# A change to a kernel

A Trainium2 kernel in raw Bass. Each change is traced through the code before it is run; then its result is given, and at the end why.

## The inputs

From the reference program:

~~~python
kernel_name = 'mk_seq_postln_d1_jaxref_r4_90f761'
_drawn_inputs = setup_inputs
def setup_inputs(seed: int=0):
    np.random.seed(seed)
    _w = jnp.asarray
    def _L0_attn_setup():
        import jax, jax.numpy as jnp
        import numpy as np
        NUM_HEADS = 16
        ATT_WINDOW = 128
        GLOBAL_SIZE = 64
        key = jax.random.key(seed)
        ks = jax.random.split(key, 10)
        B, S, HID = (1, 512, 256)
        w = lambda k: jax.random.normal(k, (HID, HID), jnp.float32) * 0.02
        b = lambda k: jax.random.normal(k, (HID,), jnp.float32) * 0.02
        return {'x': jax.random.normal(ks[0], (B, S, HID), jnp.float32), 'wq': w(ks[1]), 'bq': b(ks[2]), 'wk': w(ks[3]), 'bk': b(ks[4]), 'wv': w(ks[5]), 'bv': b(ks[6]), 'wo': w(ks[7]), 'bo': b(ks[8])}
    _L0_attn_in = _L0_attn_setup()
    def _L0_ffn_setup():
        import jax, jax.numpy as jnp
        import numpy as np
        B, T, D, E, H = (8, 512, 256, 8, 64)
        LN_EPS = 1e-05
        key = jax.random.key(seed)
        ks = jax.random.split(key, 4)
        return {'x': jax.random.normal(ks[0], (B, T, D), dtype=jnp.float32), 'Wg': jax.random.normal(ks[1], (E, D), dtype=jnp.float32) * 0.02, 'ln_scale': jnp.ones((E, D), dtype=jnp.float32), 'ln_bias': jnp.zeros((E, D), dtype=jnp.float32), 'W1': jax.random.normal(ks[2], (E, D, H), dtype=jnp.float32) * 0.02, 'b1': jnp.zeros((E, H), dtype=jnp.float32), 'W2': jax.random.normal(ks[3], (E, H, D), dtype=jnp.float32) * 0.02, 'b2': jnp.zeros((E, D), dtype=jnp.float32)}
    _L0_ffn_in = _L0_ffn_setup()
    _d = {'L0_attn_x': _L0_attn_in['x'], 'L0_attn_wq': _L0_attn_in['wq'], 'L0_attn_bq': _L0_attn_in['bq'], 'L0_attn_wk': _L0_attn_in['wk'], 'L0_attn_bk': _L0_attn_in['bk'], 'L0_attn_wv': _L0_attn_in['wv'], 'L0_attn_bv': _L0_attn_in['bv'], 'L0_attn_wo': _L0_attn_in['wo'], 'L0_attn_bo': _L0_attn_in['bo'], 'L0_ffn_Wg': _L0_ffn_in['Wg'], 'L0_ffn_ln_scale': _L0_ffn_in['ln_scale'], 'L0_ffn_ln_bias': _L0_ffn_in['ln_bias'], 'L0_ffn_W1': _L0_ffn_in['W1'], 'L0_ffn_b1': _L0_ffn_in['b1'], 'L0_ffn_W2': _L0_ffn_in['W2'], 'L0_ffn_b2': _L0_ffn_in['b2']}
    _x0 = _d['L0_attn_x']
    _d['L0_attn_x'] = jax.random.normal(jax.random.fold_in(jax.random.key(seed), 1), (2, 2048, 256), dtype=_x0.dtype)
    del _x0
    return _d
def setup_inputs(seed=0):
    import zlib
    import numpy as np
    out = dict(_drawn_inputs(seed))
    spreads = {'L0_ffn_ln_scale': (1.0, 0.6),
     'L0_ffn_ln_bias': (0.0, 2.0),
     'L0_ffn_b1': (0.0, 0.8),
     'L0_ffn_b2': (0.0, 0.1)}
    factors = {'L0_attn_wq': 8.0,
     'L0_attn_bq': 8.0,
     'L0_attn_wk': 8.0,
     'L0_attn_bk': 40.745,
     'L0_attn_wv': 8.0,
     'L0_attn_bv': 4.929,
     'L0_attn_wo': 5.678,
     'L0_attn_bo': 5.328}
    for name, (base, spread) in spreads.items():
        noise = np.random.default_rng([zlib.crc32(name.encode()), seed]).standard_normal(out[name].shape)
        drawn = base * np.exp(spread * noise) if base else spread * noise
        out[name] = jnp.asarray(drawn.astype(out[name].dtype))
    for name, factor in factors.items():
        out[name] = (out[name] * factor).astype(out[name].dtype)
    return out
~~~

## The kernel

This version passes the check below. Parts that the changes do not touch are left out, as marked.

~~~python
import concourse.bass as bass
from concourse import mybir
from contextlib import ExitStack
def windowed_attention_then_top1_experts(
    nc: bass.Bass,
    x_dram: bass.AP,
    wq_dram: bass.AP,
    bq_dram: bass.AP,
    wk_dram: bass.AP,
    bk_dram: bass.AP,
    wv_dram: bass.AP,
    bv_dram: bass.AP,
# ... lines 13 to 22 left out
):
# ... lines 24 to 30 left out
    P = 128
    B, S, HID = x_dram.shape
    HEADS = 16
    DH = HID // HEADS
# ... lines 35 to 38 left out
    NW = B * S // WINDOW
    WPB = S // WINDOW
    KC = HID // P
    UNITS = 4
    HPU = HEADS // UNITS
    VP = 32
    VA = DH + 1
    NV = HEADS * VA
    EXW = NV + HEADS
    SCALE = float(DH) ** -0.5
# ... lines 49 to 62 left out
    with ctx:
        def sb(name, shape, dt=fp32):
            return ctx.enter_context(nc.sbuf_tensor(name, shape, dt))
        def sem(name):
            return ctx.enter_context(nc.semaphore(name))
        with ExitStack() as first:
            w_raw = first.enter_context(nc.sbuf_tensor("w_raw", [P, 4, KC, HID], fp32))
            shifted = first.enter_context(nc.sbuf_tensor("shifted", [P, UNITS, HPU * P], fp32))
            probs = first.enter_context(nc.sbuf_tensor("probs", [P, UNITS, HPU * P], fp32))
# ... lines 72 to 75 left out
        wT = sb("wT", [P, 4, KC, HID])
# ... lines 77 to 79 left out
        ident = sb("ident", [P, P])
# ... lines 81 to 89 left out
        zero_w = sb("zero_w", [P, P])
# ... lines 91 to 94 left out
        xgT = sb("xgT", [P, KC, P])
        qg = sb("qg", [P, KC, 2, P])
        kg = sb("kg", [P, KC, P])
        vg = sb("vg", [P, HEADS * VP])
        pg = sb("pg", [P, UNITS, HPU * P])
        mg_raw = sb("mg_raw", [P, HEADS])
        g_row = sb("g_row", [P, EXW])
        table = sb("table", [P, NW * EXW])
        xsum = sb("xsum", [P, B, WPB // 2 * HID])
        xsumT = sb("xsumT", [P, B, KC, P])
        v_all = sb("v_all", [P, B * NV])
# ... lines 106 to 110 left out
        pvT = sb("pvT_t", [P, 512])
# ... lines 112 to 116 left out
        rest = sb("rest_t", [P, 2, NV])
        gl = sb("gl_t", [P, NV])
        num = sb("num_t", [P, 2, NV])
# ... lines 120 to 134 left out
        vecT = sb("vecT", [P, KC, NVEC])
# ... lines 136 to 151 left out
        xhT = xsum[:, 0, :].rearrange("p (b c n) -> p b c n", b=2, c=KC)
# ... lines 153 to 155 left out
        hit = sb("hit", [P, TG, EXPERTS])
        onehot = sb("onehot", [P, TG, 3, EXPERTS], bf16)
        ohT = sb("ohT", [3 * EXPERTS, 2, GT], bf16)
        hT = xsum[:, 1, :].rearrange("p (f n) -> p f n", f=FC)
        hm = table[:, 0:4096].rearrange("p (b f n) -> p b f n", b=2, f=FC)
        ysum = table[:, 4096:6144].rearrange("p (b t n) -> p b t n", b=2, t=TG)
        ystat = sb("ystat", [P, 2, TG, 2])
        yrs = sb("yrs", [P, 2, TG])
        yout = table[:, 6144:8192].rearrange("p (b t n) -> p b t n", b=2, t=TG)
        yvar = sb("yvar", [P, TG])
        ytmp = sb("ytmp", [P, TG])
        scratch = nc.dram_tensor("global_sums", (P, EXW), fp32, kind="Internal").ap()
        ps = ctx.enter_context(nc.psum_tensor("ps", [P, 8, 512], fp32))
        ps_score = [ps[:, 0, :], ps[:, 1, :]]
        ps_dT = [ps[:, 2, :], ps[:, 3, :]]
        ps_xq = ps[:, 4, :]
# ... lines 172 to 177 stand in the diff
            return slice(32 * u, 32 * u + 32)
        def by_head(ap):
            return ap.rearrange("p (c u a) -> p u c a", c=KC, u=UNITS)
        def heads_of(u):
            return [(c, a, 8 * c + 2 * u + a) for c in range(KC) for a in range(2)]
        def keys(ap):
            return ap.rearrange("p (c a j) -> p c a j", c=KC, a=2)
        def wide(ap):
            return ap.rearrange("p (h e) -> p h e", e=VA)
        def padded(ap):
            return ap.rearrange("p (h e) -> p h e", e=VP)
        def row(ap, w, width):
            return ap[:, bass.ds(w * width, width)]
        def need(eng, s, count):
            if not isinstance(count, int) or count > 0:
                eng.wait_ge(s, count)
        ld_xg, ld_bo, ld_gate, ld_w1, ld_w2, ld_b = (
            sem(n) for n in ("ld_xg", "ld_bo", "ld_gate", "ld_w1", "ld_w2", "ld_b"))
        ld_w = [sem(f"ld_proj{i}") for i in range(4)]
        ld_x = [sem(f"ld_x{i}") for i in range(8)]
        pool_const = sem("pool_const")
        dve_const = sem("dve_const")
        consts_ready = sem("consts_ready")
        table_zero = sem("table_zero")
        wT_in_psum = sem("wT_in_psum")
        wqk_ready = sem("wqk_ready")
        wvo_ready = sem("wvo_ready")
        vecT_in_psum = sem("vecT_in_psum")
        vecT_ready = sem("vecT_ready")
        xgT_in_psum = sem("xgT_in_psum")
# ... lines 208 to 214 stand in the diff
        b1_in_psum = sem("b1_in_psum")
        gs_in_psum = sem("gs_in_psum")
        gs_scaled = sem("gs_scaled")
        gs_max = sem("gs_max")
        gs_shifted = sem("gs_shifted")
        gT_in_psum = sem("gT_in_psum")
        g_probs = sem("g_probs")
        g_pv = sem("g_pv")
        g_pvT_ready = sem("g_pvT_ready")
        g_sums_in_psum = sem("g_sums_in_psum")
        g_sums_ready = sem("g_sums_ready")
        g_stored = sem("g_stored")
        guards_in_table = sem("guards_in_table")
        sums_in_table = sem("sums_in_table")
        pool_step = sem("pool_step")
        xsumT_in_psum = sem("xsumT_in_psum")
        xsumT_ready = sem("xsumT_ready")
        vall_in_psum = sem("vall_in_psum")
        vall_ready = sem("vall_ready")
# ... lines 234 to 298 left out
        WQ, WK, WV, WO = range(4)
# ... lines 300 to 325 left out
        def _(sp):
# ... lines 327 to 350 left out
            sp.wait_ge(gs_max, 2 * UNITS)
            sp.dma_start(scratch[:, NV:EXW], g_row[:, NV:EXW]).then_inc(g_stored, 16)
            sp.wait_ge(g_stored, 16)
            sp.wait_ge(table_zero, 1)
            sp.dma_start(to_table[:, :, NV:EXW], by_window[:, :, NV:EXW]).then_inc(guards_in_table, 16)
            sp.wait_ge(g_sums_ready, 1)
            sp.dma_start(scratch[:, 0:NV], g_row[:, 0:NV]).then_inc(g_stored, 16)
            sp.wait_ge(g_stored, 32)
            sp.dma_start(to_table[:, :, 0:NV], by_window[:, :, 0:NV]).then_inc(sums_in_table, 16)
# ... lines 360 to 377 left out
        def _(pool):
            pool.memset(zeros16[:], 0.0).then_inc(pool_const, 1)
            pool.memset(ident[:], 0.0).then_inc(pool_const, 1)
# ... lines 381 to 383 left out
            for m in (ident, ident_b):
# ... lines 385 to 393 left out
            pool.memset(vg[:], 0.0).then_inc(pool_const, 1)
            pool.wait_ge(pool_const, 12)
            pool.memset(padded(va[:].rearrange("p b n -> p (b n)"))[:, :, DH:VA], 1.0).then_inc(pool_const, 1)
            pool.memset(padded(vg[:])[:, :, DH:VA], 1.0).then_inc(pool_const, 1)
            pool.memset(table[:], 0.0).then_inc(table_zero, 1)
            for b in range(B):
# ... lines 400 to 403 left out
                pool.tensor_tensor(xsum[:, b, 0:n], rows[:, base:base + n], rows[:, base + n:base + 2 * n],
                                   ALU.add).then_inc(pool_step, 1)
                k = 1
                while n > HID:
                    n //= 2
                    pool.wait_ge(pool_step, 4 * b + k)
                    done = pool.tensor_tensor(xsum[:, b, 0:n], xsum[:, b, 0:n], xsum[:, b, n:2 * n], ALU.add)
                    done.then_inc(pool_step, 1)
# ... lines 412 to 418 left out
            def step(t, p, steady=False):
# ... lines 420 to 426 left out
                if prev:
# ... lines 428 to 432 left out
                    r = wide(rest[:, 1 - p, :])
                    pool.tensor_tensor(r, r, e[:, 0:HEADS].unsqueeze(2).broadcast_to([P, HEADS, VA]),
                                       ALU.mult).then_inc(rest_step, 1)
                    pool.tensor_tensor(wide(gl[:]), wide(table[:, bass.ds((t - 1) * EXW, NV)]),
                                       e[:, HEADS:2 * HEADS].unsqueeze(2).broadcast_to([P, HEADS, VA]),
# ... lines 438 to 442 left out
                if pp:
                    if not steady and t == 2:
                        pool.wait_ge(out_bias_ready, 1)
# ... lines 446 to 453 left out
                if cur:
# ... lines 455 to 458 left out
                    pool.tensor_tensor(e_arg[:, p, HEADS:2 * HEADS], table[:, bass.ds(t * EXW + NV, HEADS)],
                                       guard[:, p, :], ALU.subtract).then_inc(e_arg_ready, 1)
                if prev:
                    need(pool, aT_in_psum, t - 2)
                    pool.wait_ge(rden_ready, t)
                    pool.tensor_tensor(attn[:, 1 - p, :].rearrange("p (h e) -> p h e", e=DH),
                                       wide(num[:, 1 - p, :])[:, :, 0:DH],
                                       rden[:, 1 - p, :].unsqueeze(2).broadcast_to([P, HEADS, DH]),
# ... lines 467 to 492 left out
        def _(act):
            for i, src in enumerate((wg_dram, ln_scale_dram, ln_bias_dram)):
                act.dma_start(vec_rows[EXPERTS * i:EXPERTS * (i + 1), :], src).then_inc(ld_gate, 16)
            for i, src in enumerate((bq_dram, bk_dram, bv_dram)):
                act.dma_start(vec_rows[3 * EXPERTS + i:3 * EXPERTS + i + 1, :],
                              src.rearrange("(a n) -> a n", a=1)).then_inc(ld_gate, 16)
            act.dma_start(b1_rows[:], b1_dram.rearrange("(c e) h -> c (e h)", e=EPC)).then_inc(ld_gate, 16)
            act.wait_ge(pool_const, 1)
            act.activation(e_val[:, 0, 0:HEADS], zeros16[:], ACT.Exp)
            def copy(dst, src):
                return act.activation(dst, src, ACT.Copy)
            act.wait_ge(xgT_in_psum, 1)
            copy(xgT[:].rearrange("p c n -> p (c n)"), ps[:, 5, 0:HID]).then_inc(xgT_ready, 1)
            act.wait_ge(vecT_in_psum, 1)
            copy(b1[:], ps[:, 4, KC * NVEC:KC * NVEC + FC])
            copy(vecT[:].rearrange("p c n -> p (c n)"), ps[:, 4, 0:KC * NVEC]).then_inc(vecT_ready, 1)
# ... lines 509 to 520 stand in the diff
                    act.activation(xh[:, j, :], row(rows, w, HID), ACT.Copy, scale=rs2[:, bass.ds(w, 1)]).then_inc(xh_ready, 1)
            def evacuate(n, p, pair, more):
                need(act, zT_in_psum, n - 1)
                need(act, low_ready, 2 * (n - 1))
                act.wait_ge(xhT_in_psum, 2 * n + pair + 1)
                act.activation(xhT[:, p, :, pair * 2 * P:(pair + 1) * 2 * P].rearrange("p c (t n) -> p t c n", t=2),
                               group_banks(n)[pair].rearrange("p (t c n) -> p t c n", t=2, c=KC), ACT.Copy).then_inc(xhT_ready, 1)
                if more:
                    scale_rows(n + 1, pair)
            def keep_logits(n):
                need(act, z_in_psum, n)
                act.wait_ge(zT_in_psum, n + 1)
                copy(zT[:], group_banks(n)[2][:, 0:P]).then_inc(zT_ready, 1)
            def keep_onehot(n, p):
                need(act, y_in_psum, 4 * (n - 1))
                act.wait_ge(ohT_in_psum, n + 1)
                act.activation(ohT[:, p, :], group_banks(n)[2][0:3 * EXPERTS, 2 * P:2 * P + GT // 2].bitcast(bf16),
                               ACT.Copy).then_inc(ohT_ready, 1)
            def step(t, p, steady=False):
                nxt, cur, prev, pp = (live(t + k, steady) for k in (1, 0, -1, -2))
                def exp(w, u):
# ... lines 542 to 544 left out
                    act.activation(probs[:, u, :], ps_dT[u % 2], ACT.Exp).then_inc(probs_ready, 1)
# ... lines 546 to 552 left out
                if nxt:
                    need(act, kv_in_psum, t)
                    act.wait_ge(xT_in_psum, t + 2)
                    copy(xT[:, 1 - p, :, :].rearrange("p c n -> p (c n)"), ps_xq[:, 0:HID]).then_inc(xT_ready, 1)
                if prev:
                    exp(t - 1, 3)
                if not steady and t == NW:
                    evacuate(0, 0, 1, True)
                if pp:
                    need(act, o_in_psum, t - 3)
                    act.wait_ge(aT_in_psum, t - 1)
                    copy(aT[:, p, :, :].rearrange("p c n -> p (c n)"), ps_rao[:, 0:HID]).then_inc(aT_ready, 1)
                if nxt:
                    need(act, scores_in_psum, 4 * t)
                    act.wait_ge(kv_in_psum, t + 2)
                    for c in range(KC):
                        last = act.activation(kT[:, 1 - p, c, :], ps_kv[:, c * P:(c + 1) * P], ACT.Identity,
                                              bias=bk_col[:, c:c + 1])
                    last.then_inc(k_ready, 1)
                if cur:
                    exp(t, 0)
                if prev:
# ... lines 575 to 580 stand in the diff
                    for k in kept:
                        act.wait_ge(k, 16 * (EARLY // 2))
                    act.wait_ge(ln_ready, 1)
                    for pair in range(2):
                        scale_rows(0, pair)
                if not steady and t == NW + 1:
                    keep_onehot(0, 0)
                if nxt:
                    need(act, pv_in_psum, 4 * t)
                    copy(padded(va[:, 1 - p, :])[:, :, 0:DH],
                         ps_kv[:, HID:2 * HID].rearrange("p (h e) -> p h e", e=DH)).then_inc(v_ready, 1)
                if cur:
                    exp(t, 1)
            step(-1, 1)
            for u in range(UNITS):
                act.wait_ge(gT_in_psum, u + 1)
# ... lines 597 to 611 stand in the diff
                for c in range(FC):
                    if cur:
                        need(act, hm_ready, 4 * n + c - 3)
                        act.wait_ge(h_in_psum, 4 * n + c + 1)
                        act.activation(hT[:, c, :], ps[:, c % 2, :], ACT.Gelu, bias=b1s[:, c:c + 1]).then_inc(h_ready, 1)
                    if nxt and c < 2:
                        evacuate(n + 1, 1 - p, c, live_group(n + 2, steady))
                    if nxt and c == 2:
                        keep_logits(n + 1)
                if nxt:
                    keep_onehot(n + 1, 1 - p)
                if not steady and n == 1:
                    for k in kept:
                        act.wait_ge(k, 16 * (NW // 2))
                    act.wait_ge(ln_ready, 2)
            act.wait_ge(ffn_w_ready, 1)
            expert_steps(act, step)
        @block.vector
        def _(dve):
# ... lines 631 to 636 left out
            dve.tensor_scalar(pbits[:, 0:1], pid[:], DH, None, ALU.bitwise_and)
# ... lines 638 to 644 left out
            link(dve.tensor_scalar(q_scale[:, 1, :], pvals[:, 0:1].broadcast_to([P, P]), float(DH), SCALE, ALU.is_equal, ALU.mult))
            for b in range(B):
# ... lines 647 to 650 left out
            for i in (WQ, WK):
                if i == WK:
                    link(dve.memset(zero_w[:], 1.0))
                    link(dve.scalar_tensor_tensor(zero_w[:, 0:P:STRIDE], zero_w[:, 0:P:STRIDE], is_glob[:],
                                                  zero_w[:, 0:P:STRIDE], ALU.subtract, ALU.mult))
                dve.wait_ge(wT_in_psum, i + 1)
                dve.tensor_copy(wT[:, i, :, :].rearrange("p c n -> p (c n)"), ps[:, i, :]).then_inc(wqk_ready, 1)
            dve.tensor_scalar(neg_zero_w[:], zero_w[:], -1.0, None, ALU.mult)
            dve.tensor_scalar(cut_cols[:].rearrange("p h g -> p (h g)"), is_glob[:].broadcast_to([P, HPU * GPW]), CUT, None, ALU.mult)
            for b in range(B):
                dve.tensor_scalar(wide(v_all[:, b * NV:(b + 1) * NV])[:, :, DH], is_glob[:].broadcast_to([P, HEADS]),
# ... lines 662 to 665 left out
            dve.wait_ge(vecT_ready, 1)
# ... lines 667 to 671 left out
            for c in range(KC):
                last = dve.scalar_tensor_tensor(qg[:, c, :, :], ps[:, 6, c * P:(c + 1) * P].unsqueeze(1).broadcast_to([P, 2, P]),
# ... lines 674 to 677 left out
            def scale(u):
                dve.wait_ge(gs_in_psum, u + 1)
                for b in range(B):
                    factor = g_factor[b * GLOBALS:(b + 1) * GLOBALS, b * GLOBALS:(b + 1) * GLOBALS]
                    last = dve.tensor_tensor(in_batch(b, dg[:, u, :]), in_batch(b, ps[:, u, :]),
                                             factor.unsqueeze(1).unsqueeze(1).broadcast_to([GLOBALS, KC, 2, GLOBALS]), ALU.mult)
                last.then_inc(gs_scaled, 1)
            def maximum(u):
                dve.wait_ge(gs_scaled, u + 1)
                for b in range(B):
# ... lines 688 to 690 left out
            def subtract(u):
                dve.wait_ge(gs_max, 2 * UNITS)
                for b in range(B):
                    last = dve.tensor_tensor(in_batch(b, dg[:, u, :]), in_batch(b, dg[:, u, :]),
                                             by_head(g_row[b * GLOBALS:(b + 1) * GLOBALS, NV:EXW])[:, u].unsqueeze(3)
# ... lines 696 to 709 left out
            def factors(first, end, k0, k1):
# ... lines 711 to 713 left out
                for k in range(k0, k1):
                    if k == 0:
                        dve.wait_ge(moments_ready, end)
                        last = dve.tensor_scalar(nx[:, part], var, EPS, None, ALU.add)
                    else:
                        dve.wait_ge(ln_step, (0 if first == 0 else FACTOR_STEPS - 1) + k)
                    if 1 <= k <= n:
                        last = newton_of(k - 1, nx[:, part], r, nt[:, part])
                    if k == n + 1:
                        last = dve.tensor_tensor(var1[:, part], r, r, ALU.mult)
                    if k == n + 2:
                        last = dve.tensor_tensor(var1[:, part], var1[:, part], var, ALU.mult)
                    if k == n + 3:
                        last = dve.tensor_scalar(var1[:, part], var1[:, part], EPS, None, ALU.add)
                    if n + 4 <= k < FACTOR_STEPS - 1:
                        last = newton_of(k - n - 4, var1[:, part], rs2[:, part], nt[:, part])
# ... lines 730 to 735 stand in the diff
                need(dve, low_ready, 2 * (n - 1))
                dve.wait_ge(xhT_ready, 2 * n + pair + 1)
                dve.tensor_copy(xh_part[0][:, p, :, half], xhT[:, p, :, half]).then_inc(high_ready, 1)
            ROUTE_STEPS = 5
            def route(k, n):
                z = group_banks(n)[2][:, P:2 * P].rearrange("p (t e) -> p t e", e=VP)[:, :, 0:EXPERTS]
                dve.wait_ge(z_in_psum, n + 1) if k == 0 else dve.wait_ge(route_step, 4 * n + k)
                if k == 0:
                    dve.tensor_reduce(zmax[:, 0, :], z, op=ALU.max, axis=AX.X).then_inc(route_step, 1)
                if k == 1:
                    dve.tensor_tensor(hit[:], z, zmax[:, 0, :].unsqueeze(2).broadcast_to([P, TG, EXPERTS]),
                                      ALU.is_equal).then_inc(route_step, 1)
                if k == 2:
                    dve.tensor_tensor(hit[:], hit[:], rank[:].unsqueeze(1).broadcast_to([P, TG, EXPERTS]),
                                      ALU.mult).then_inc(route_step, 1)
                if k == 3:
# ... lines 752 to 757 left out
            for u in range(UNITS):
                if u + 1 < UNITS:
                    scale(u + 1)
                maximum(u)
            dve.wait_ge(gs_max, UNITS)
            dve.tensor_scalar(g_row[:, NV:EXW], mg_raw[:], 0.0, None, ALU.max).then_inc(gs_max, UNITS)
            for u in range(UNITS):
                subtract(u)
            def step(t, p, steady=False):
# ... lines 767 to 771 left out
                def bound(u):
# ... lines 773 to 775 left out
                    dve.tensor_tensor(by_head(guard[:, p, :])[:, u], by_head(row_max[:, p, :])[:, u],
                                      by_head(table[:, bass.ds(t * EXW + NV, HEADS)])[:, u], ALU.max).then_inc(guard_ready, 1)
# ... lines 778 to 792 left out
                if cur:
# ... lines 794 to 796 left out
                    dve.tensor_tensor(rest[:, p, :], ps_rao[:, 0:NV], v_all[:, bass.ds(t // WPB * NV, NV)],
# ... lines 798 to 833 left out
                if prev:
# ... lines 835 to 839 left out
                    sums = ps_pv.rearrange("p (u c a e) -> p c u a e", u=UNITS, c=KC, a=2)
                    for c in range(KC):
                        half = slice(c * NV // KC, (c + 1) * NV // KC)
                        view = num[:, 1 - p, half].rearrange("p (u a e) -> p u a e", u=UNITS, a=2)
                        last = dve.tensor_tensor(view, sums[:, c, :, :, 0:VA],
                                                 rest[:, 1 - p, half].rearrange("p (u a e) -> p u a e", u=UNITS, a=2), ALU.add)
                    last.then_inc(num_ready, 1)
                elif pp:
                    dve.wait_ge(bn_ready, t - 1)
                if pp:
                    dve.bn_aggr(mean_var[:, p, :], bn6[:, 0, :]).then_inc(stats_ready, 1)
                if prev:
                    if pp:
                        dve.wait_ge(stats_ready, t - 1)
                    dve.wait_ge(num_ready, t)
                    dve.reciprocal(rden[:, 1 - p, :], wide(num[:, 1 - p, :])[:, :, DH]).then_inc(rden_ready, 1)
                elif pp:
# ... lines 857 to 862 stand in the diff
                    for k in range(ROUTE_STEPS):
                        route(k, 0)
            dve.wait_ge(ld_w1, 16 * KC)
            for c in range(KC):
                last = dve.tensor_tensor(w1s[:, c, :].rearrange("p (e h) -> p e h", h=EH), w1[:, c, :, :],
                                         vecT[:, c, EXPERTS:2 * EXPERTS].unsqueeze(2).broadcast_to([P, EXPERTS, EH]), ALU.mult)
            link(last)
            high, low = w1_part
            link(dve.tensor_copy(high[:], w1s[:]))
            dve.tensor_tensor(low[:], w1s[:], high[:].bitcast(fp32), ALU.subtract)
            step(-1, 1)
            dve.wait_ge(ld_b, 48)
            dve.tensor_scalar(b2_sel[:, 0:1], pvals[:, 1:2], 1.5, None, ALU.is_le)
            dve.tensor_scalar(b2_sel[:, 2:3], pvals[:, 1:2], 3.5, None, ALU.is_ge)
            link(dve.tensor_copy(b2_h[:, 0, :], b2_f[:]))
            link(dve.tensor_tensor(b2_t[:, 0, :], b2_f[:], b2_h[:, 0, :], ALU.subtract))
            link(dve.tensor_copy(b2_h[:, 1, :], b2_t[:, 0, :]))
            link(dve.tensor_tensor(b2_t[:, 1, :], b2_t[:, 0, :], b2_h[:, 1, :], ALU.subtract))
            link(dve.tensor_tensor(b2_sel[:, 1:2], b2_sel[:, 0:1], b2_sel[:, 2:3], ALU.add))
            link(dve.tensor_scalar(b2_sel[:, 1:2], b2_sel[:, 1:2], -1.0, 1.0, ALU.mult, ALU.add))
            rs = slice(0, 3 * EXPERTS)
# ... lines 884 to 897 stand in the diff
                dve.wait_ge(k, 16 * (EARLY // 2))
            dve.wait_ge(b1_in_psum, 1)
            for k in range(EPC):
                part = slice(k * EH, (k + 1) * EH)
                last = dve.tensor_tensor(b1s[part, :], ps[part, 0, k:EPC * FC:EPC], b1[part, :], ALU.add)
            last.then_inc(ffn_w_ready, 1)
            def step(n, p, steady=False):
                nxt, cur, prev, pp = (live_group(n + k, steady) for k in (1, 0, -1, -2))
                y = yrs[:, p, :]
                def newton(k):
                    at = NEWTON_STEPS * (n - 2)
                    if k == 0:
                        dve.wait_ge(ystat_ready, n - 1)
                        last = dve.tensor_scalar(yvar[:], ystat[:, p, :, 1], EPS, None, ALU.add)
                    else:
                        dve.wait_ge(y_newton, at + k)
# ... lines 914 to 922 left out
                def finish(j):
# ... lines 924 to 927 left out
                    dve.scalar_tensor_tensor(ysum[:, 1 - p, j, :], row(rows, w, HID), rs1[:, bass.ds(w, 1)],
                                             ps[:, 4 + j % 2, 0:HID], ALU.mult, ALU.add).then_inc(ysum_ready, 1)
# ... lines 930 to 932 left out
                for c in range(FC):
                    if cur:
# ... lines 935 to 937 left out
                        dve.tensor_tensor(hm[:, p, c, :], ps[:, 2 + c % 2, :], hT[:, c, :], ALU.mult).then_inc(hm_ready, 1)
# ... lines 939 to 969 left out
        def _(pe):
            mm = nc.tensor.matmul
            def product(out, lhsT, rhs):
                for c in range(KC):
                    last = mm(out, lhsT(c), rhs(c), start=(c == 0), stop=(c == KC - 1))
                return last
            pe.wait_ge(pool_const, 6)
            pe.wait_ge(ld_xg, 16)
            for c in range(KC):
                last = nc.tensor.transpose(ps[:, 5, c * P:(c + 1) * P], xg[:, c * P:(c + 1) * P], ident[:])
            last.then_inc(xgT_in_psum, 1)
            for i in range(4):
                pe.wait_ge(ld_w[i], 16)
                for oc in range(KC):
                    for ic in range(KC):
                        last = nc.tensor.transpose(ps[:, i, ic * HID + oc * P:ic * HID + (oc + 1) * P],
                                                   w_raw[:, i, oc, ic * P:(ic + 1) * P], ident[:])
                last.then_inc(wT_in_psum, 1)
            pe.wait_ge(ld_gate, 112)
            for c in range(KC):
                last = nc.tensor.transpose(ps[:, 4, c * NVEC:(c + 1) * NVEC],
                                           vec_rows[:, c * P:(c + 1) * P], ident[0:NVEC, 0:NVEC])
            last = nc.tensor.transpose(ps[:, 4, KC * NVEC:KC * NVEC + FC], b1_rows[:], ident[0:FC, 0:FC])
            last.then_inc(vecT_in_psum, 1)
            pe.wait_ge(xgT_ready, 1)
            pe.wait_ge(wqk_ready, 1)
            for o in range(KC):
                last = product(ps[:, 6, o * P:(o + 1) * P], lambda c: wT[:, WQ, c, o * P:(o + 1) * P], lambda c: xgT[:, c, :])
# ... lines 998 to 1006 stand in the diff
                mm(ps_rao[:, 0:NV], neg_zero_w[:], padded(va[:, 1 - p, :])[:, :, 0:VA], start=True, stop=True).then_inc(r_in_psum, 1)
            def turn_rows(n, pair):
                need(pe, xhT_ready, 2 * n + pair)
                pe.wait_ge(xh_ready, 4 * n + 2 * pair + 2)
                for j in range(2):
                    for k in range(KC):
                        last = nc.tensor.transpose(group_banks(n)[pair][:, (j * KC + k) * P:(j * KC + k + 1) * P],
                                                   xh[:, 2 * pair + j, k * P:(k + 1) * P], ident[:])
                last.then_inc(xhT_in_psum, 1)
            def logits(n, p):
                pe.wait_ge(xhT_ready, 2 * n + 2)
                need(pe, ohT_ready, n)
                for k in range(KC):
                    for j in range(TG):
                        last = mm(group_banks(n)[2][quad(j), 0:P], gate[:, k, :], xhT[:, p, k, j * P:(j + 1) * P],
                                  start=(k == 0), stop=(k == KC - 1), tile_position=(0, 32 * j))
                last.then_inc(zT_in_psum, 1)
            def turn_logits(n):
                pe.wait_ge(zT_ready, n + 1)
                nc.tensor.transpose(group_banks(n)[2][:, P:2 * P], zT[:], ident[:]).then_inc(z_in_psum, 1)
# ... lines 1027 to 1032 left out
            def step(t, p, steady=False):
                nxt, cur, prev, pp = (live(t + k, steady) for k in (1, 0, -1, -2))
                def scores(u):
# ... lines 1036 to 1040 left out
                    for i, (c, a, _) in enumerate(heads_of(u)):
                        last = mm(ps_score[u % 2][:, i * P:(i + 1) * P], qm[quad(u), p, c, a, :], kT[quad(u), p, c, :],
                                  start=True, stop=True)
                    last.then_inc(scores_in_psum, 1)
                def turn(w, u):
                    g = 4 * w + u
                    need(pe, probs_ready, g - 1)
                    pe.wait_ge(cut_ready, g + 1)
                    for i in range(HPU):
                        last = nc.tensor.transpose(ps_dT[u % 2][:, i * P:(i + 1) * P], shifted[:, u, i * P:(i + 1) * P], ident[:])
                    last.then_inc(dT_in_psum, 1)
                def weigh(w, u, pw):
                    pe.wait_ge(probs_ready, 4 * w + u + 1)
                    if u == 0:
                        need(pe, num_ready, w)
                    for i, (_, _, h) in enumerate(heads_of(u)):
                        last = mm(ps_pv[quad(i), u * P:(u + 1) * P], va[:, pw, h * VP:(h + 1) * VP],
                                  probs[:, u, i * P:(i + 1) * P], start=True, stop=True, tile_position=(0, 32 * i))
                    last.then_inc(pv_in_psum, 1)
                if cur:
                    scores(0)
                if prev:
                    turn(t - 1, 2)
# ... lines 1064 to 1070 stand in the diff
                    pe.wait_ge(xs_ready[1 - p], 16 * ((t + 1) // 2 + 1))
                    for c in range(KC):
                        last = nc.tensor.transpose(ps_xq[:, c * P:(c + 1) * P], xs[:, 1 - p, c * P:(c + 1) * P], ident[:])
                    last.then_inc(xT_in_psum, 1)
                if cur:
                    scores(1)
                if prev:
                    turn(t - 1, 3)
                    if not steady and t == NW:
                        turn_rows(0, 1)
                    weigh(t - 1, 1, 1 - p)
                if pp:
                    if cur:
                        pe.wait_ge(rest_ready, t + 1)
                    pe.wait_ge(attn_ready, t - 1)
                    for c in range(KC):
                        last = nc.tensor.transpose(ps_rao[:, c * P:(c + 1) * P], attn[:, p, c * P:(c + 1) * P], ident[:])
                    last.then_inc(aT_in_psum, 1)
                if not steady and t == NW + 1:
                    pe.wait_ge(ld_w1, 16 * KC)
                    for f in range(FC):
                        last = product(ps[:, 0, f * EPC:(f + 1) * EPC],
                                       lambda c: w1[:, c, f * EPC:(f + 1) * EPC, :].rearrange("p e h -> p (e h)"),
                                       lambda c: vecT[:, c, 2 * EXPERTS + f * EPC:2 * EXPERTS + (f + 1) * EPC])
                    last.then_inc(b1_in_psum, 1)
                    turn_onehot(0)
                if nxt:
                    pe.wait_ge(xT_ready, t + 2)
                    for o in range(KC):
                        last = product(ps_xq[:, HID + o * P:HID + (o + 1) * P], lambda c: wT[:, WQ, c, o * P:(o + 1) * P],
                                       lambda c: xT[:, 1 - p, c, :])
                    last.then_inc(q_in_psum, 1)
                    need(pe, v_ready, t + 1)
                    for o in range(KC):
                        product(ps_kv[:, o * P:(o + 1) * P], lambda c: wT[:, WK, c, o * P:(o + 1) * P],
                                lambda c: xT[:, 1 - p, c, :])
                    product(ps_kv[:, HID:2 * HID], lambda c: xT[:, 1 - p, c, :], lambda c: wT[:, WV, c, :]).then_inc(kv_in_psum, 1)
# ... lines 1108 to 1114 stand in the diff
                    weigh(t - 1, 3, 1 - p)
                if not steady and t == NW:
                    logits(0, 0)
                if pp:
                    pe.wait_ge(aT_ready, t - 1)
                    product(ps_rao[:, 0:HID], lambda c: aT[:, p, c, :], lambda c: wT[:, WO, c, :]).then_inc(o_in_psum, 1)
                if cur:
                    scores(3)
                    turn(t, 1)
                if prev:
                    pe.wait_ge(pvT_ready, t)
                    for i in range(UNITS):
                        last = nc.tensor.transpose(ps_pv[:, i * P:(i + 1) * P], pvT[:, i * P:(i + 1) * P], ident[:])
                    last.then_inc(sums_in_psum, 1)
                if not steady and t == NW:
# ... lines 1130 to 1135 stand in the diff
                for i, (c, a, _) in enumerate(heads_of(u)):
                    last = mm(ps[:, u, i * P:(i + 1) * P], qg[quad(u), c, a, :], kg[quad(u), c, :], start=True, stop=True)
                last.then_inc(gs_in_psum, 1)
            step(-1, 1)
            for u in range(UNITS):
                pe.wait_ge(gs_shifted, u + 1)
                for i in range(HPU):
                    last = nc.tensor.transpose(ps[:, u, i * P:(i + 1) * P], dg[:, u, i * P:(i + 1) * P], ident[:])
                last.then_inc(gT_in_psum, 1)
            pe.wait_ge(kvg_ready, 2)
            for u in range(UNITS):
                pe.wait_ge(g_probs, u + 1)
                for i, (_, _, h) in enumerate(heads_of(u)):
                    last = mm(ps_pv[quad(i), u * P:(u + 1) * P], vg[:, h * VP:(h + 1) * VP], pg[:, u, i * P:(i + 1) * P],
# ... lines 1150 to 1171 stand in the diff
            def step(n, p, steady=False):
                nxt, cur, prev = (live_group(n + k, steady) for k in (1, 0, -1))
                for c in range(FC):
                    if cur:
                        if c == 0:
                            if not steady and n == 0:
                                pe.wait_ge(ffn_w_ready, 1)
                            pe.wait_ge(high_ready, 2 * n + 2)
                            pe.wait_ge(low_ready, 2 * n + 2)
                        need(pe, h_ready, 4 * n + c - 1)
                        terms = [(k, a, b) for k in range(KC) for a, b in ((0, 0), (1, 0), (0, 1))]
                        for i, (k, a, b) in enumerate(terms):
                            last = mm(ps[:, c % 2, :], w1_part[a][:, k, c * P:(c + 1) * P],
                                      xh_part[b][:, p, k, :], start=(i == 0), stop=(i == len(terms) - 1))
                        last.then_inc(h_in_psum, 1)
                        if c == 0:
                            pe.wait_ge(ohT_ready, n + 1)
                        need(pe, hm_ready, 4 * n + c - 1)
                        mm(ps[:, 2 + c % 2, :], pick[:, c, :], ohT[:, p, :], start=True, stop=True).then_inc(mask_in_psum, 1)
# ... lines 1191 to 1198 left out
                    if prev:
# ... lines 1200 to 1203 left out
                        y = ps[:, 4 + c % 2, 0:HID]
                        for f in range(FC):
                            mm(y, hm[:, 1 - p, f, c * P:(c + 1) * P], w2[:, f, :], start=(f == 0), stop=False)
                        mm(y, ohT[:, 1 - p, c * P:(c + 1) * P], b2_stack[:], start=False, stop=True).then_inc(y_in_psum, 1)
# ... lines 1208 to 1232 left out
~~~

## The check

Each version is built for the chip and then run in the instruction-level simulator with its race detector on. The run must end, and the outputs must be finite and agree with the reference within bounds. A version can fail by a data race, a semaphore race, a deadlock, NaN or inf, wrong values, a read of memory that it has not written, or a refusal by the build. The simulator fills memory that was never written with NaN and refuses most reads of bytes that still belong to an earlier tile.

## Change 1, to the kernel above

~~~diff
--- before.py
+++ after.py
@@ -172,6 +172,8 @@
         ps_kv = ps[:, 5, :]
         ps_rao = ps[:, 6, :]
         ps_pv = ps[:, 7, :]
+        def batch_bank(b):
+            return ps_dT[0] if b == 0 else ps_pv
         def group_banks(n):
             return (ps[:, 0, :], ps[:, 1, :], ps[:, 4, :]) if isinstance(n, int) and n == 0 else (ps[:, 6, :], ps[:, 6, :], ps[:, 7, :])
         def quad(u):
@@ -208,7 +210,8 @@
         xgT_ready = sem("xgT_ready")
         qg_in_psum = sem("qg_in_psum")
         qg_ready = sem("qg_ready")
-        kvg_in_psum = sem("kvg_in_psum")
+        kg_in_psum = sem("kg_in_psum")
+        vg_in_psum = sem("vg_in_psum")
         kvg_ready = sem("kvg_ready")
         bias_in_psum = sem("bias_in_psum")
         out_bias_ready = sem("out_bias_ready")
@@ -509,12 +512,16 @@
             for i in (WV, WO):
                 act.wait_ge(wT_in_psum, i + 1)
                 copy(wT[:, i, :, :].rearrange("p c n -> p (c n)"), ps[:, i, :]).then_inc(wvo_ready, 1)
-            act.wait_ge(kvg_in_psum, 1)
+            act.wait_ge(kg_in_psum, 1)
             act.wait_ge(pool_const, 14)
             for c in range(KC):
                 last = act.activation(kg[:, c, :], ps[:, 7, c * P:(c + 1) * P], ACT.Identity, bias=bk_col[:, c:c + 1])
             last.then_inc(kvg_ready, 1)
-            copy(padded(vg[:])[:, :, 0:DH], ps[:, 7, HID:2 * HID].rearrange("p (h e) -> p h e", e=DH)).then_inc(kvg_ready, 1)
+            act.wait_ge(vg_in_psum, 1)
+            copy(padded(vg[:])[:, :, 0:DH], ps[:, 4, HID:2 * HID].rearrange("p (h e) -> p h e", e=DH)).then_inc(kvg_ready, 1)
+            def keep_xsumT(b):
+                act.wait_ge(xsumT_in_psum, b + 1)
+                copy(xsumT[:, b, :, :].rearrange("p c n -> p (c n)"), batch_bank(b)[:, 0:HID]).then_inc(xsumT_ready, 1)
             def scale_rows(n, pair):
                 for j in (2 * pair, 2 * pair + 1):
                     w = TG * n + j
@@ -575,6 +582,8 @@
                     need(act, sums_in_psum, t - 1)
                     act.wait_ge(pv_in_psum, 4 * t)
                     copy(pvT[:], ps_pv).then_inc(pvT_ready, 1)
+                if not steady and t == 0:
+                    keep_xsumT(1)
                 if not steady and t == NW:
                     keep_logits(0)
                 if not steady and t == NW - 1:
@@ -597,15 +606,12 @@
                 act.activation(pg[:, u, :], ps[:, u, :], ACT.Exp).then_inc(g_probs, 1)
             act.wait_ge(g_pv, 1)
             copy(pvT[:], ps_pv).then_inc(g_pvT_ready, 1)
-            for b in range(B):
-                act.wait_ge(xsumT_in_psum, b + 1)
-                copy(xsumT[:, b, :, :].rearrange("p c n -> p (c n)"), ps[:, 2 + b, 0:HID]).then_inc(xsumT_ready, 1)
-                if b == 0:
-                    act.wait_ge(g_sums_in_psum, 1)
-                    for c in range(KC):
-                        last = copy(g_row[:, c * NV // KC:(c + 1) * NV // KC].rearrange("p (u a e) -> p u a e", u=UNITS, a=2),
-                                    ps_pv.rearrange("p (u c a e) -> p c u a e", u=UNITS, c=KC, a=2)[:, c, :, :, 0:VA])
-                    last.then_inc(g_sums_ready, 1)
+            keep_xsumT(0)
+            act.wait_ge(g_sums_in_psum, 1)
+            for c in range(KC):
+                last = copy(g_row[:, c * NV // KC:(c + 1) * NV // KC].rearrange("p (u a e) -> p u a e", u=UNITS, a=2),
+                            ps_pv.rearrange("p (u c a e) -> p c u a e", u=UNITS, c=KC, a=2)[:, c, :, :, 0:VA])
+            last.then_inc(g_sums_ready, 1)
             attention_steps(act, step, first=0)
             def step(n, p, steady=False):
                 nxt, cur, prev = (live_group(n + k, steady) for k in (1, 0, -1))
@@ -730,6 +736,10 @@
                     if k == FACTOR_STEPS - 1:
                         last = dve.tensor_tensor(rs2[:, part], r, rs2[:, part], ALU.mult)
                     last.then_inc(ln_ready if k == FACTOR_STEPS - 1 else ln_step, 1)
+            def keep_values(b):
+                dve.wait_ge(vall_in_psum, b + 1)
+                dve.tensor_copy(wide(v_all[:, b * NV:(b + 1) * NV])[:, :, 0:DH],
+                                batch_bank(b)[:, HID:2 * HID].rearrange("p (h e) -> p h e", e=DH)).then_inc(vall_ready, 1)
             def take_high(n, p, pair):
                 half = slice(pair * 2 * P, (pair + 1) * 2 * P)
                 need(dve, h_in_psum, 4 * (n - 1))
@@ -857,6 +867,8 @@
                     dve.wait_ge(stats_ready, t - 1)
                 if pp:
                     dve.tensor_copy(row(stats, t - 2, 2), mean_var[:, p, :]).then_inc(moments_ready, 1)
+                if not steady and t == 0:
+                    keep_values(1)
                 if not steady and t == NW:
                     for pair in range(2):
                         take_high(0, 0, pair)
@@ -884,14 +896,11 @@
             link(dve.tensor_scalar(b2_t[:, 2, :], b2_t[:, 1, :], b2_sel[rs, 2:3], None, ALU.mult))
             link(dve.scalar_tensor_tensor(b2_t[:, 0, :], b2_h[:, 1, :], b2_sel[rs, 1:2], b2_t[:, 2, :], ALU.mult, ALU.add))
             dve.scalar_tensor_tensor(b2_stack[:], b2_h[:, 0, :], b2_sel[rs, 0:1], b2_t[:, 0, :], ALU.mult, ALU.add)
-            for b in range(B):
-                dve.wait_ge(vall_in_psum, b + 1)
-                dve.tensor_copy(wide(v_all[:, b * NV:(b + 1) * NV])[:, :, 0:DH],
-                                ps[:, 2 + b, HID:2 * HID].rearrange("p (h e) -> p h e", e=DH)).then_inc(vall_ready, 1)
+            keep_values(0)
             dve.wait_ge(bias_in_psum, 1)
             dve.wait_ge(ld_bo, 16)
             dve.tensor_tensor(out_bias[:], ps_pv[:, 0:HID], bo_wide[:], ALU.add).then_inc(out_bias_ready, 1)
-            dve.wait_ge(vall_ready, B)
+            dve.wait_ge(vall_ready, 1)
             dve.wait_ge(guards_in_table, 16)
             attention_steps(dve, step, first=0)
             for k in kept:
@@ -998,9 +1007,18 @@
             last.then_inc(qg_in_psum, 1)
             pe.wait_ge(wqk_ready, 2)
             for o in range(KC):
-                product(ps[:, 7, o * P:(o + 1) * P], lambda c: wT[:, WK, c, o * P:(o + 1) * P], lambda c: xgT[:, c, :])
+                last = product(ps[:, 7, o * P:(o + 1) * P], lambda c: wT[:, WK, c, o * P:(o + 1) * P], lambda c: xgT[:, c, :])
+            last.then_inc(kg_in_psum, 1)
             pe.wait_ge(wvo_ready, 2)
-            product(ps[:, 7, HID:2 * HID], lambda c: xgT[:, c, :], lambda c: wT[:, WV, c, :]).then_inc(kvg_in_psum, 1)
+            product(ps[:, 4, HID:2 * HID], lambda c: xgT[:, c, :], lambda c: wT[:, WV, c, :]).then_inc(vg_in_psum, 1)
+            def sum_rows(b):
+                pe.wait_ge(pool_step, 4 * (b + 1))
+                for c in range(KC):
+                    last = mm(batch_bank(b)[:, c * P:(c + 1) * P], xsum[:, b, c * P:(c + 1) * P], zero_w[:], start=True, stop=True)
+                last.then_inc(xsumT_in_psum, 1)
+            def sum_values(b):
+                pe.wait_ge(xsumT_ready, b + 1)
+                product(batch_bank(b)[:, HID:2 * HID], lambda c: xsumT[:, b, c, :], lambda c: wT[:, WV, c, :]).then_inc(vall_in_psum, 1)
             def window_sums(t, p):
                 need(pe, residual_ready, t - 1)
                 pe.wait_ge(v_ready, t + 2)
@@ -1064,7 +1082,8 @@
                     if not steady and t == NW:
                         turn_rows(0, 0)
                     if not steady and t == 1:
-                        pe.wait_ge(out_bias_ready, 1)
+                        sum_values(1)
+                        pe.wait_ge(vall_ready, B)
                     weigh(t - 1, 0, 1 - p)
                 if nxt:
                     need(pe, q_ready, t + 1)
@@ -1108,7 +1127,7 @@
                 if cur:
                     scores(2)
                     if not steady and t == 0:
-                        pe.wait_ge(vall_ready, B)
+                        pe.wait_ge(vall_ready, 1)
                     turn(t, 0)
                 if prev:
                     weigh(t - 1, 2, 1 - p)
@@ -1130,6 +1149,9 @@
                     turn_logits(0)
                 if nxt and (steady or t >= 0):
                     window_sums(t, p)
+                if not steady and t == 0:
+                    pe.wait_ge(out_bias_ready, 1)
+                    sum_rows(1)
             pe.wait_ge(qg_ready, 1)
             pe.wait_ge(kvg_ready, 1)
             for u in range(UNITS):
@@ -1150,22 +1172,15 @@
                               start=True, stop=True, tile_position=(0, 32 * i))
             last.then_inc(g_pv, 1)
             window_sums(-1, 1)
-            for b in range(B):
-                pe.wait_ge(pool_step, 4 * (b + 1))
-                for c in range(KC):
-                    last = mm(ps[:, 2 + b, c * P:(c + 1) * P], xsum[:, b, c * P:(c + 1) * P], zero_w[:], start=True, stop=True)
-                last.then_inc(xsumT_in_psum, 1)
-                if b == 0:
-                    pe.wait_ge(g_pvT_ready, 1)
-                    for i in range(UNITS):
-                        last = nc.tensor.transpose(ps_pv[:, i * P:(i + 1) * P], pvT[:, i * P:(i + 1) * P], ident[:])
-                    last.then_inc(g_sums_in_psum, 1)
+            sum_rows(0)
+            pe.wait_ge(g_pvT_ready, 1)
+            for i in range(UNITS):
+                last = nc.tensor.transpose(ps_pv[:, i * P:(i + 1) * P], pvT[:, i * P:(i + 1) * P], ident[:])
+            last.then_inc(g_sums_in_psum, 1)
+            sum_values(0)
             pe.wait_ge(consts_ready, 1)
             pe.wait_ge(g_sums_ready, 1)
             product(ps_pv[:, 0:HID], lambda c: bv_wide[:, c, :], lambda c: wT[:, WO, c, :]).then_inc(bias_in_psum, 1)
-            for b in range(B):
-                pe.wait_ge(xsumT_ready, b + 1)
-                product(ps[:, 2 + b, HID:2 * HID], lambda c: xsumT[:, b, c, :], lambda c: wT[:, WV, c, :]).then_inc(vall_in_psum, 1)
             attention_steps(pe, step, first=0)
             pe.wait_ge(residual_ready, NW)
             pe.wait_ge(ld_w2, 16)
~~~

### Trace

1. The diff in order.
 - `batch_bank(b)`: bank 2 (`ps_dT[0]`) for b=0, bank 7 (`ps_pv`) for b=1.
 - Semaphores: `kvg_in_psum` is replaced by `kg_in_psum` and `vg_in_psum`.
 - ACT setup: K of the global rows is still read from bank 7. V is now read from bank 4, columns 256:512. A new `keep_xsumT(b)` reads columns 0:256 of `batch_bank(b)`.
 - ACT step: `keep_xsumT(1)` at t=0, after the `pvT` block and before the `v_ready` copy.
 - ACT after the global softmax: the loop over b becomes `keep_xsumT(0)` plus the `g_row` copy.
 - DVE: `keep_values(b)` is defined. It is called for b=1 near the end of step 0 and for b=0 before the steps, and the `vall_ready` wait drops from B to 1.
 - PE setup: K goes to bank 7 and V to bank 4, with `sum_rows(b)` and `sum_values(b)` defined.
 - PE step: at t=1 `sum_values(1)` and `vall_ready >= B` precede `weigh`. At t=0 the wait before `turn(t, 0)` becomes 1. The end of step 0 gains `out_bias_ready` and `sum_rows(1)`.
 - PE before the steps: `sum_rows(0)`, the bank 7 transposes, `sum_values(0)`, then the bias product.

2. V of the global rows in bank 4: does PE overwrite `vecT` bytes still being read? ACT copies `b1` and `vecT` out of bank 4 before its two `wvo_ready` copies. PE waits `wvo_ready, 2` before the V product. ScalarE is strict FIFO by the Trainium skill's page on PSUM, so those reads are finished. This closes.

3. The next writer of bank 4 is `step(-1, 1)` on PE. Before it PE waits `qg_ready, 1` and `kvg_ready, 1`. The first `kvg_ready` increment is the K activation, while the V copy from bank 4 gives the second. In `step(-1, 1)`, `need(pe, q_ready, t + 1)` has count 0 and issues nothing. What remains is `xs_ready[1 - p]`, then transposes into `ps_xq[:, 0:HID]`, bank 4 columns 0:256. Is that write ordered after ACT's read of bank 4 columns 256:512? No printed wait does it, since `kvg_ready, 2` comes only after this step. The issuer of the `xs` loads is left out.

4. The bytes of step 3 are disjoint. The same-byte writer, the Q product into 256:512, waits `xT_ready, 1`, and ACT issues that copy after the V copy. So only the bank is shared. The Trainium skill's PSUM page says two engines in one bank and quadrant collide even on disjoint columns. The two do not necessarily meet in time: four groups of four score matmuls lie between the `kvg_ready` wait and the transposes. This stays open as a possible bank conflict.

5. Batch 0 through bank 2. `sum_rows(0)` comes after PE has waited `g_probs` up to 4, so ACT has read all four transposed score banks. ACT waits `xsumT_in_psum, 1`, copies, and makes `xsumT_ready` 1. PE's `sum_values(0)` waits that before writing 256:512. DVE waits `vall_in_psum, 1`, copies, and makes `vall_ready` 1. PE's `turn(0, 0)` waits `vall_ready, 1` before it rewrites bank 2. Bank 3 is no longer used by a batch; its last read was the exponential counted by `g_probs`. This closes.

6. Bank 7 before the steps. ACT copies `pvT` (`g_pvT_ready`), PE transposes into bank 7, ACT copies `g_row` (`g_sums_ready`), PE writes the bias product, and DVE reads it and raises `out_bias_ready`. PE's end of step 0 waits `out_bias_ready, 1` before `sum_rows(1)` writes bank 7. The hand-overs are ordered.

7. `v_all` for batch 0 needs only `vall_ready >= 1`. `t // WPB` selects batch 1 only from t = WPB on, after `keep_values(1)` in step 0 on DVE. The narrower DVE wait reads the right batch.

8. Now step 0, on ACT. NW is 32, taking `WINDOW` as 128 from the inputs' `ATT_WINDOW`, its own line being left out; either way `nxt` holds at t=0. The order is: the xT copy, the kT activations (`k_ready`), `exp(0, 0)`, then the new `keep_xsumT(1)`, which issues `act.wait_ge(xsumT_in_psum, 2)`. Only behind it, in the same queue, stands `copy(padded(va[:, 1 - p, :])...).then_inc(v_ready, 1)`.

9. `xsumT_in_psum` receives 1 from `sum_rows(0)` and its second increment from `sum_rows(1)`. The only printed call of `sum_rows(1)` is the last thing in PE's step 0. Can PE reach it while ACT is stopped at `keep_xsumT(1)`?

10. PE's step 0 in order: `scores(0)`, the xT transposes, `scores(1)`, the Q product (`xT_ready, 2`), the K and V products (`need(pe, v_ready, 1)`, already met), `scores(2)`, `turn(0, 0)`, `scores(3)`, `turn(0, 1)`. Then comes `if nxt and (steady or t >= 0): window_sums(t, p)`, and only after that `pe.wait_ge(out_bias_ready, 1)` and `sum_rows(1)`.

11. `window_sums(0, p)` begins with `need(pe, residual_ready, -1)`, which issues nothing, and then `pe.wait_ge(v_ready, t + 2)`, that is `v_ready >= 2`. The count of `v_ready`: ACT's `step(-1, 1)` gives 1, which satisfies `window_sums(-1, 1)` with its wait for 1. ACT's step 0 gives the second. Could another increment exist in the left-out lines? The passing waits `t + 1` and `t + 2` fit exactly one increment per ACT step, and the matmul reads `va[:, 1 - p, :]`, the very buffer that this ACT copy writes. The second count therefore belongs to the copy behind `keep_xsumT(1)`.

12. The cycle follows. ACT at `xsumT_in_psum >= 2` needs PE's `sum_rows(1)`. PE at `v_ready >= 2` stands before `sum_rows(1)` and needs ACT's V copy, which is behind the ACT wait. Both queues are in program order at their waits, so no timing avoids this.

13. Could the removed code have hidden the same cycle? It produced both `xsumT_in_psum` counts before `attention_steps(pe, step, first=0)`, and ACT consumed them before its own steps. The cycle is new.

14. The remaining places. `sum_rows(1)` waits `pool_step, 8`, which the Pool prologue supplies. DVE's `keep_values(1)` waits `vall_in_psum, 2`, raised by PE at t=1 after `turn(0, 2)`. That turn needs `cut_ready >= 3`, whose increments are in left-out lines, so a second cycle there is undecided. All new operands are PE writes to PSUM or ACT/DVE reads of PSUM at fp32, which are legal.

15. Weighing. The cycle of step 12 holds on every schedule and stops the kernel in attention step 0. The bank 4 overlap of steps 3 and 4 lies earlier in the program, but it is only possible: the issuer of the `xs` loads is left out. The forecast is a deadlock between the ScalarE and TensorE queues, with the bank conflict as the lesser alternative.

Verdict before the run: it deadlocks (chance of passing: 3 in 100).

### Result

The version failed with a data race.

~~~text
RaceCondition: Single-core race (core 0)
READ(vecT) without proper synchronization with prior op WRITE(vecT) which is Activation instruction #11, but this READ is only synchronized with Activation instructions through #9.
Prior Instruction I-631 : ACT Activation out=[dt.float32@vecT_set:[[54, 128], [1, 54]]] in=[dt.float32@ps_set+2048:[[4096, 128], [1, 54]], 0, 1, 0] func=ActivationFunctionType.Copy  update:S[vecT_ready]++1
Current Instruction I-638 : ACT Activation wait:S[pool_const]>=14 out=[dt.float32@kg_set:[[256, 128], [1, 128]]] in=[dt.float32@ps_set+3584:[[4096, 128], [1, 128]], dt.float32@vecT_set+25:[[54, 128], [27, 1]], 1, 0] func=ActivationFunctionType.Identity 
~~~

## Trying a fix

I-638, the `kg` activation, reads `bk_col` from `vecT`, which ACT instruction #11 (I-631) writes; its waits cover ACT only through #9. Formerly `kvg_in_psum` followed PE's `wvo_ready, 2`, raised after the `vecT` copy. `kg_in_psum` precedes that wait and carries back only `xgT_ready`. ACT needs `vecT_ready >= 1` at this read, which keeps K early. Hidden behind it is the cycle of trace steps 8 to 12: `keep_xsumT(1)` must follow the `v_ready` copy. Step 14's second cycle, possible through left-out lines, closes if `sum_values(1)` directly follows `sum_rows(1)`, ahead of `turn(0, 2)`. Steps 3 and 4 leave bank 4 shared; PE needs `kvg_ready >= 2` before `step(-1, 1)`.

~~~diff
--- before.py
+++ after.py
@@ -514,4 +514,5 @@
                 copy(wT[:, i, :, :].rearrange("p c n -> p (c n)"), ps[:, i, :]).then_inc(wvo_ready, 1)
             act.wait_ge(kg_in_psum, 1)
+            act.wait_ge(vecT_ready, 1)
             act.wait_ge(pool_const, 14)
             for c in range(KC):
@@ -583,6 +584,4 @@
                     act.wait_ge(pv_in_psum, 4 * t)
                     copy(pvT[:], ps_pv).then_inc(pvT_ready, 1)
-                if not steady and t == 0:
-                    keep_xsumT(1)
                 if not steady and t == NW:
                     keep_logits(0)
@@ -599,4 +598,6 @@
                     copy(padded(va[:, 1 - p, :])[:, :, 0:DH],
                          ps_kv[:, HID:2 * HID].rearrange("p (h e) -> p h e", e=DH)).then_inc(v_ready, 1)
+                if not steady and t == 0:
+                    keep_xsumT(1)
                 if cur:
                     exp(t, 1)
@@ -1083,5 +1084,4 @@
                         turn_rows(0, 0)
                     if not steady and t == 1:
-                        sum_values(1)
                         pe.wait_ge(vall_ready, B)
                     weigh(t - 1, 0, 1 - p)
@@ -1153,4 +1153,5 @@
                     pe.wait_ge(out_bias_ready, 1)
                     sum_rows(1)
+                    sum_values(1)
             pe.wait_ge(qg_ready, 1)
             pe.wait_ge(kvg_ready, 1)
@@ -1159,4 +1160,5 @@
                     last = mm(ps[:, u, i * P:(i + 1) * P], qg[quad(u), c, a, :], kg[quad(u), c, :], start=True, stop=True)
                 last.then_inc(gs_in_psum, 1)
+            pe.wait_ge(kvg_ready, 2)
             step(-1, 1)
             for u in range(UNITS):
~~~

`vecT_ready` is raised by the very write that the message names, so the read is ordered. ACT now raises `v_ready` to 2 before it waits for `xsumT_in_psum >= 2`, so PE reaches `sum_rows(1)`, and DVE's last wait of step 0 needs only PE's step 0. The remaining risk is left-out code: a cut for unit 0 or 1 that needs DVE past its step 0 would deadlock, and another transitive order may have been lost. Passing is likely. Chance of passing: 80 in 100.

The patched version passed the check.

The pass bears out the missing `vecT` order and agrees with the moved `keep_xsumT(1)`; the patched version was not run on a chip. It cures the race. The `sum_values(1)` move rests on a guess at left-out lines: PE now waits for ACT's `xsumT` copy at the end of step 0. The earlier `kvg_ready` wait, which makes the later one redundant, was not tested alone.

## Why change 1 failed

A same-engine read on ScalarE still needs a semaphore path to its writer or an explicit drain between them. The message shows the missing synchronization for this pair. In the passing kernel `act.wait_ge(kvg_in_psum, 1)` supplied the path, because both `wvo_ready` copies that PE had waited for stand behind the `vecT` copy in ACT's queue. `wqk_ready` could not replace it, since DVE raises it before its own `vecT_ready` wait.

The second rule is for the cycle: a wait may not stand in a queue ahead of an increment that its own producer needs first.

The Trainium skill's VectorE page supports the first rule: stale `[P,1]` operands were measured back to back, also on ScalarE. Here two copies lie between, and one intervening op removed the measured effect on DVE, so harm on a chip is unclear.

The trace in hindsight. Step 2 stopped short. It asked only about "`vecT` bytes still being read" in bank 4 and did not follow `vecT` in SBUF to its reader, `bias=bk_col[:, c:c + 1]`. Step 1 listed the split semaphore, but no step asked what else `kvg_in_psum` had ordered. The printed `pe.wait_ge(wvo_ready, 2)`, now below the `kg_in_psum` increment, would have shown it. Step 2's answer for bank 4 stands. Step 14 looked only at new operands and so left out the SBUF bias of the K activation, an old operand whose wait had changed, and step 15 then forecast the deadlock without the earlier race on `vecT`.

The cycle of steps 8 to 12 holds in the code, but the race stopped the run first, so that deadlock was not run. The patched version places `keep_xsumT(1)` after the V copy and before `exp(t, 1)`, and lacks the cycle. The printed lines do not decide whether step 14's second cycle existed.

The open bank 4 question of steps 3 and 4 is also closed there, by `pe.wait_ge(kvg_ready, 2)` before `step(-1, 1)`. A collision in the failing version was not run.

To carry over. When one semaphore is split so that a consumer starts earlier, list everything the old wait ordered through the producer's own waits, including the consumer engine's own earlier writes such as a bias column, and check each against the new wait.
